# A change to a kernel

A Trainium2 kernel in raw Bass. Each change is traced through the code before it is run; then its result is given, and at the end why.

## The inputs

From the reference program:

~~~python
kernel_name = 'mk_prb_d2_jaxref_r8_a6a3e3'
~~~

The reference program's inputs, by name, type and shape:

~~~text
L0_attn_u: float32 [4, 256, 512]
L0_attn_Lambda_ri: float32 [64, 2]
L0_attn_p_ri: float32 [64, 2]
L0_attn_q_ri: float32 [64, 2]
L0_attn_Vc_ri: float32 [64, 64, 2]
L0_attn_Ct_ri: float32 [1, 64, 2]
L0_attn_Bp: float32 [64, 1]
L0_attn_D: float32 [1]
L0_attn_log_step: float32 [1]
L0_ffn_W_gate: float32 [1376, 512]
L0_ffn_W_up: float32 [1376, 512]
L0_ffn_W_down: float32 [512, 1376]
L1_attn_wq: float32 [512, 6144]
L1_attn_wkv: float32 [512, 8256]
L1_attn_wo: float32 [4096, 512]
L1_ffn_W_base: float32 [512, 512]
L1_ffn_b_base: float32 [512]
L1_ffn_W_gate: float32 [8, 512]
L1_ffn_W_thr: float32 [512]
L1_ffn_b_thr: float32 [1]
L1_ffn_A_w: float32 [8, 16, 512]
L1_ffn_B_w: float32 [8, 512, 16]
~~~

## The kernel

This version passes the check below. Parts that the changes do not touch are left out, as marked.

~~~python
from contextlib import ExitStack
import concourse.bass as bass
from concourse import mybir
P = 128
F32 = mybir.dt.float32
F32R = mybir.dt.float32r
ALU = mybir.AluOpType
ACT = mybir.ActivationFunctionType
AX_X = mybir.AxisListType.X
BATCH, SEQ, DM = 4, 256, 512
TOK = BATCH * SEQ
NT = TOK // P
# ... lines 13 to 21 left out
HEADS, DH = 32, 128
QK_SCALE = float(192) ** -0.5
GH = 4
NG = HEADS // GH
PAIRS = GH * BATCH
# ... lines 27 to 38 left out
EVACUATED = P2, P4, P5, P3
# ... lines 40 to 47 left out
    steps = []
    for word in text.split():
        kind, rest = word[0], word[1:].split(".")
        if kind in "PLQM":
# ... lines 52 to 114 left out
def is_long(step):
    return step[0] == "P" and step[2] in EVACUATED or step[0] == "Q" and step[2] in (P4, P5, P3)
# ... lines 117 to 134 left out
LAST_SPLITS = [task for task in SPLITS if task[0] == "form" and task[1] < GH or task[0] == "wv" and task[1] == 1
# ... lines 136 to 145 left out
BLOCKS = 4
def matmul3(nc, out, w_hi, w_lo, x_hi, x_lo, first, last):
    nc.tensor.matmul(out, w_hi, x_hi, start=first, stop=False)
    nc.tensor.matmul(out, w_hi, x_lo, start=False, stop=False)
    return nc.tensor.matmul(out, w_lo, x_hi, start=False, stop=last)
def as_f32(ap):
    return ap.bitcast(F32)
def layer0(nc, sem, shared, ins, ffn_sb, token_sb, expert_sb, small_sb, mix_sb):
    acc, xT_hi, xT_lo, ident, ident_dram, banks, y_done = shared
# ... lines 155 to 261 left out
    F_PLACE = {P1: 0, P2: 1, P6: 2, P3: 3, P7: 4, P4: 5, P5: 6}
# ... lines 263 to 265 left out
    def f_product(f, i):
        return NP * (f - ND) + F_ORDER.index(i) + 1
# ... lines 268 to 275 left out
    def f_bank(f, i):
        if i in F_SHORT:
            return SHORT_BANKS[(len(F_SHORT) * (f - ND) + F_SHORT.index(i)) % 3]
# ... lines 279 to 446 left out
    def scalar_program(act, ahead):
# ... lines 448 to 454 left out
        def xT_evac(n, bank):
            act.wait_ge(xT_done, n + 1)
            t = n % NT
            nc.scalar.activation(xT_hi[:, :, t * P:(t + 1) * P],
                                 banks[:, bank, :].rearrange("p (k n) -> p k n", k=KD),
                                 ACT.Copy).then_inc(xT_hi_done, 1)
        def keep_last(tiles, bank, first):
            for t in tiles:
                act.wait_ge(xT_lo_done, t + 1)
                nc.scalar.activation(xT_last[:, t * P:(t + 1) * P], banks[:, bank + t - first, (KD - 1) * P:],
                                     ACT.Copy).then_inc(xT_kept, 1)
# ... lines 466 to 469 left out
        def h_hi(f, bank):
            act.wait_ge(h_done, f + 1)
            nc.scalar.activation(hT_hi[:, f], banks[:, bank], ACT.Copy).then_inc(h_hi_done, 1)
        def x_copy(t):
            act.wait_ge(xT_lo_done, t + 1)
            nc.scalar.activation(xh_f[:, t, 2 * P:], banks[:, D + t, 0:2 * P], ACT.Copy).then_inc(x_copied, 1)
        def b1_copy(t):
            act.wait_ge(xT_lo_done, TH + t + 1)
            nc.scalar.activation(b1_f[:, t, :], banks[:, D + t, 0:2 * P], ACT.Copy).then_inc(b1_copied, 1)
        def mixed_f_evac(t):
            act.wait_ge(f_mixed, t + 1)
            nc.scalar.activation(tF_hi[:, :, t * P:(t + 1) * P], mixed_f[:, t % 2], ACT.Copy).then_inc(f_mixed_hi, 1)
        def form_hi_part(f, part):
            stage = gu_stage[:, f % 2].rearrange("p m (i c) n -> p m i c n", i=2)
            src, first, end, last = {BY_RAW: (stage[:, 0], 0, 2, P2), BY_S2: (stage[:, 0, 0:1], 2, 3, P6),
                                     BY_S3: (stage[:, 1], 4, 6, P4), BY_S1: (s1[:, :].unsqueeze(1), 6, 7, P5),
                                     BY_S4: (stage[:, 0, 1:2], 3, 4, P3)}[part]
            if f > ND:
                act.wait_ge(f_prod, f_product(f - 1, last))
# ... lines 489 to 492 left out
            nc.scalar.activation(form_hi[:, first:end], src, ACT.Copy).then_inc(f_hi_done, 1)
        def copy_p1(f):
# ... lines 495 to 497 left out
            nc.scalar.activation(p1, banks[:, f_bank(f, P1)], ACT.Copy).then_inc(f_copied, 1)
# ... lines 499 to 522 left out
        def second_hi(chunks):
            for c in chunks:
                act.wait_ge(g_done, NF)
                act.wait_ge(wd_used, c + 1)
                nc.scalar.activation(hT_hi[:, c], hF[:, c], ACT.Copy).then_inc(h_hi_done, 1)
        def hg_copy(tiles):
            for t in tiles:
                act.wait_ge(base_done, t + 1)
                nc.scalar.activation(hg[:, t, :], banks[:, linear_bank(t) + 1, DM - CUT:WC - CUT],
                                     ACT.Copy).then_inc(hg_done, 1)
        def mixed_evac(t):
            act.wait_ge(x_mixed, t + 1)
            nc.scalar.activation(tT_hi[:, :, t * P:(t + 1) * P], mixed[:, t % 2], ACT.Copy).then_inc(mixed_hi_done, 1)
# ... lines 536 to 539 left out
        def hwT_evac(half):
            act.wait_ge(hwT_done, half + 1)
            nc.scalar.activation(hwT[2 * half][:, :], banks[:, D, :].rearrange("p (t n) -> p t n", t=TH),
                                 ACT.Copy).then_inc(hwT_hi_done, 1)
        sqrt_var(0)
        act.wait_ge(gate_loaded, 16)
        nc.scalar.activation(gu_hi[:, 0, 0], gu_stage[:, 0, 0], ACT.Copy).then_inc(gate_hi_done, 1)
# ... lines 547 to 583 left out
        nc.scalar.activation(toep_hi[:, :], s4[:, 6, :], ACT.Copy).then_inc(toep_ready, 1)
        second_hi(range(4, NF))
        sqrt_var(2)
        for t in range(TH):
            act.wait_ge(xT_done, NT + t + 1)
            nc.scalar.activation(xh[:, t, 2 * P:], banks[:, G + t, 0:2 * P], ACT.Copy)
# ... lines 590 to 592 left out
        for t in range(TH):
            act.wait_ge(xT_done, NT + TH + t + 1)
            nc.scalar.activation(b1[:, t, :], banks[:, D + t, 0:2 * P], ACT.Copy)
# ... lines 596 to 611 left out
    def vector_program(dve, ahead):
# ... lines 613 to 675 left out
        def mix_f(t):
            t4, t2, t3, t1 = (mixed_f[:, t % 2, 2 * i:2 * i + 2] for i in range(4))
            def wide(ap):
                return ap.rearrange("p (k n) -> p k n", k=2)
            b12, b22 = wide(banks[:, D + t, 0:2 * P]), wide(banks[:, D + t, 2 * P:])
# ... lines 681 to 684 left out
            nc.vector.tensor_tensor(t1, b12, wide(xh_f[:, t, 2 * P:]), ALU.subtract)
            link(nc.vector.tensor_tensor(t4, wide(xh_f[:, t, 0:2 * P]), b12, ALU.add))
            nc.vector.tensor_tensor(t3, b22, wide(b1_f[:, t, :]), ALU.subtract)
# ... lines 688 to 720 left out
        def mix(t):
            two, t3, t1 = mixed[:, t % 2, 0:4], mixed[:, t % 2, 4:6], mixed[:, t % 2, 6:8]
            def wide(ap, n):
# ... lines 724 to 726 left out
            nc.vector.tensor_tensor(t1, wide(banks[:, D + t, 0:2 * P], 2), wide(xh[:, t, 2 * P:], 2), ALU.subtract)
            link(nc.vector.tensor_tensor(t3, wide(banks[:, D + t, 2 * P:], 2), wide(b1[:, t, :], 2), ALU.subtract))
            dve.wait_ge(x_kept, t + 1)
            nc.vector.tensor_tensor(two.rearrange("p (f k) n -> p f (k n)", f=2), wide(xh[:, t, :], 2),
# ... lines 731 to 861 left out
        def gates():
            dve.wait_ge(hg_done, NT)
            logits = hg[:, :, ER:ER + NE]
            def wide(i):
                return gt[:, i, :].unsqueeze(2).broadcast_to([P, NT, NE])
            link(nc.vector.tensor_reduce(gt[:, 2, :], logits, AX_X, ALU.max))
            nc.vector.tensor_tensor(ge, logits, wide(2), ALU.subtract).then_inc(ge_in, 1)
# ... lines 869 to 874 left out
            nc.vector.tensor_tensor(gw, ge, wide(5), ALU.mult)
            link(nc.vector.tensor_scalar(gt[:, 6, :], gt[:, 6, :], MAX_THRESHOLD, None, ALU.mult))
            link(nc.vector.tensor_tensor(gw, gw, wide(6), ALU.subtract))
# ... lines 878 to 883 left out
            link(nc.vector.tensor_tensor(gw, gw, wide(9), ALU.mult))
# ... lines 885 to 972 left out
    def tensor_program(pe, ahead):
# ... lines 974 to 1024 left out
        def f_tile(f):
            for i in F_ORDER:
# ... lines 1027 to 1032 left out
                at = F_PLACE[i]
                for c in range(FT):
                    ins = matmul3(nc, banks[:, bank], form_hi[:, at, c], form_lo[:, at, c],
# ... lines 1036 to 1154 left out
            transposes(NT + t, D + t - TH)
        for n in range(2, NT):
            linear(n)
        pe.wait_ge(base_added, NT - 2)
        ahead(0)
        pe.wait_ge(base_added, NT)
        ahead(1)
        gated_transposes(0)
        ahead(2)
        experts(range(0, 2))
        gated_transposes(1)
        ahead(3)
        experts(range(2, 4))
        ahead(4)
        experts(range(4, 6))
        ahead(5)
        experts(range(6, NT))
    return sync_program, gpsimd_program, scalar_program, vector_program, tensor_program, (h_lo_done, comb_ready, xT_done, moe_added)
def attention(nc, sem, shared, ins, late_sb, lasting_sb, pair_sb, mixed_ready, free):
    acc, xT_hi, xT_lo, ident, _, banks, y_done = shared
    w_qk, w_v, w_o, mask_dram, bounce, out = ins
    v_hi, v_lo, v_full, oT_hi, oT_lo, wo_hi, wo_lo, v_rest = late_sb
    (tT_hi, tT_lo, qT_hi, qT_lo, kT_hi, kT_lo, q_full, k_full, u2, u3, wqk_stage, form_hi, form_lo, s1, vf_hi, vf_lo,
     wvo_stage, mask) = lasting_sb
    prob, probT, pT, pT_hi, pT_lo, top, total, inv, u3v = pair_sb
    HALF_G = GH * DH // 2
    h_lo_done, comb_ready, xT_done, moe_added = free
    LONG, SHORT, S, O = (0, 1), (3, 6, 2), 4, 7
    mask_loaded = sem("mask_loaded")
    qk_loaded = [sem(f"qk_loaded{i}") for i in range(RING)]
    vo_loaded = [sem(f"vo_loaded{i}") for i in range(RING)]
    credit_given = sem("credit_given")
    prep_done = sem("prep_done")
    form_ready = sem("form_ready")
    vo_hi_done = sem("vo_hi_done")
    vo_ready = sem("vo_ready")
    prod_done = sem("prod_done")
    p1_copied = sem("p1_copied")
    mix_done = sem("mix_done")
    PROD0, MIX0 = NP, NM
    qk_hi_done = sem("qk_hi_done")
    v_done = sem("v_done")
    v_copied = sem("v_copied")
    v_split = sem("v_split")
    vprep_done = sem("vprep_done")
    vform_ready = sem("vform_ready")
    vprod_done = sem("vprod_done")
    vp1_copied = sem("vp1_copied")
    vmix_done = sem("vmix_done")
    vhi_done = sem("vhi_done")
    w_done = sem("w_done")
    w_added = sem("w_added")
    s_done = sem("s_done")
    s_top = sem("s_top")
    exp_done = sem("exp_done")
    inv_done = sem("inv_done")
    norm_done = sem("norm_done")
    t_done = sem("t_done")
    block_turned = sem("block_turned")
    bounce_out = sem("bounce_out")
    bounce_in = [sem(f"bounce_in{i}") for i in range(2)]
    pT_hi_done = sem("pT_hi_done")
    pT_ready = sem("pT_ready")
    o_done = sem("o_done")
    oT_hi_done = sem("oT_hi_done")
    oT_ready = sem("oT_ready")
    OT0 = 1
    out_done = sem("out_done")
    wait_passed = sem("wait_passed_2")
    late_oT = [w.rearrange("p i c n -> p (i c n)")[:, 0:PAIRED * TOK].rearrange("p (h t) -> p h t", h=PAIRED)
               for w in (vf_hi, vf_lo)]
    first_wv = [w[:, 1:3].rearrange("p i c n -> p (i c) n") for w in (vf_hi, vf_lo)]
    late_wo = tT_hi[:, 0:PAIRED], tT_lo[:, 0:PAIRED]
    def groups(eng, body):
        body(0, FIRST)
        for g in range(1, NG - 1):
            body(g, MIDDLE)
        body(NG - 1, LAST)
    def head(g, h):
        return g * GH + h
    def products(g, h, i):
        return g * (GH * NP) + h * NP + i + 1 + PROD0
    def mixes(g, h, m):
        return g * (GH * NM) + h * NM + m + MIX0
    def pieces(g, i):
        return g * len(PIECES) + i + 1 + AHEAD_PIECES
    def w_count(g, steps, step):
        before = 0 if steps is FIRST else g * (2 * NT) - NT
        return before + adds(steps).index(step) + 1
    def w_cols(step):
        return step[3] if len(step) > 3 else slice(0, DM)
    def value_products(g, steps, j, i):
        if steps is LAST:
            return g * (2 * NP) + j * len(LAST_VALUES) + LAST_VALUES.index(i) + 1
# ... lines 1249 to 1253 left out
    def value_evacs(g, steps, j, i):
        order = [i for i in EVACUATED if i in LAST_VALUES] if steps is LAST else EVACUATED
        return g * (2 * len(EVACUATED)) + j * len(order) + order.index(i) + 1
    def value_form(i):
        if i in (P5, P3):
            return [w[:, int(i == P5), HALF:].rearrange("p (c n) -> p c n", c=FT) for w in (xT_hi, xT_lo)]
        at = (P1, P6, P7, P2, P4).index(i)
        return vf_hi[:, at], vf_lo[:, at]
# ... lines 1262 to 1265 left out
    def u2v(j):
        return v_rest[:, :, j + 2, HALF_G:]
# ... lines 1268 to 1289 left out
        bank = turn_bank(g, ("P", h, i))
        half = int(i in (P5, P3))
        two, cols = slice(2 * half, 2 * half + 2), slice(half * HALF, (half + 1) * HALF)
        tiles = bank.rearrange("p (b r n) -> p b r n", b=2, r=2)
        if i in (P2, P3):
            return (tiles[:, :, 1], qT_hi[:, two], qT_lo[:, two]), (tiles[:, :, 0], q_full[:, two])
        return (bank, kT_hi[:, cols], kT_lo[:, cols]), (tiles[:, :, 0], k_full[:, two])
    def row_tiles(p):
        yield 0, prob[:, 0:P], banks[:, S + p % 2, 0:P], mask[:, P:2 * P]
        yield 1, prob[:, P:3 * P], banks[:, S + p % 2, 2 * P:4 * P], mask[:, :]
    by_vector, by_tensor = [], []
    for g in range(NG):
        for step in FIRST if g == 0 else LAST if g == NG - 1 else MIDDLE:
            if step[0] == "Z":
                by_vector.append(g * PAIRS + step[1])
            elif step[0] == "T":
                by_tensor.append(g * PAIRS + step[1])
    def bounces(g, n):
        return by_vector.index(g * PAIRS + n)
    def same_side(g, n):
        return [pair for pair in by_vector if pair % 2 == n % 2 and pair <= g * PAIRS + n]
    def landings(g, n):
        return 64 * len(same_side(g, n))
    def is_turned(g, n):
        return g * PAIRS + n in by_tensor
    def turned(g, n):
        return by_tensor.index(g * PAIRS + n) + 1
    def by_block(ap):
        return ap.rearrange("p (b a i) -> p b a i", a=BLOCKS, i=P // BLOCKS)
    def landed(n):
        return pT[:, n % 2].rearrange("p (a b i) -> p b a i", a=BLOCKS, b=3)
    def second_keys(n):
        return landed(n)[:, 2]
    def sync_program(sp):
        def load_qk(g, h):
            if h >= RING:
                sp.wait_ge(form_ready, g * (GH * NP) + (h - 1) * NP)
            sp.dma_start(wqk_stage[:, h % RING], w_qk[head(g, h)]).then_inc(qk_loaded[h % RING], 16)
        def load_vo(g, i, src):
            sp.wait_ge(vo_ready, pieces(g, i) - RING)
            sp.dma_start(wvo_stage[:, i % RING], src).then_inc(vo_loaded[i % RING], 16)
        def source(g, i, task):
            kind, n, h = task
            return w_v[g + (i >= 4), 2 * n + h] if kind == "wv" else w_o[g * GH + n * PAIRED + h]
        def bounce_pair(g, steps, n):
            turn = bounces(g, n)
            sp.wait_ge(block_turned, turn + 1)
            if landings(g, n) > 64:
                sp.wait_ge(bounce_in[n % 2], landings(g, n) - 64)
            sp.dma_start(bounce[n % 2], probT[:, :]).then_inc(bounce_out, 16)
            sp.wait_ge(bounce_out, 16 * (turn + 1))
            if g * PAIRS + n >= 2:
                sp.wait_ge(o_done, g * PAIRS + n - 1)
            side = P // BLOCKS
            for c in range(BLOCKS):
                sp.dma_start(
                    pT[c * side:(c + 1) * side, n % 2].rearrange("j (a n) -> j a n", a=BLOCKS),
                    bounce[n % 2][:, c * 3 * side:(c + 1) * 3 * side].rearrange("(a j) n -> j a n", a=BLOCKS),
                ).then_inc(bounce_in[n % 2], 16)
        def group(g, steps):
            order = LAST_PIECES if steps is LAST else PIECES
            for step in steps:
                kind, n = step[0], step[1]
                if kind == "D":
                    load_vo(g, n, source(g, n if steps is not LAST else 0, order[n]))
                elif kind == "K":
                    load_qk(g, n)
                elif kind == "Z":
                    bounce_pair(g, steps, n)
        sp.wait_ge(credit_given, 1)
        sp.wait_ge(h_lo_done, 2 * NF)
        for h in range(RING):
            sp.dma_start(wqk_stage[:, h], w_qk[h]).then_inc(qk_loaded[h], 16)
        sp.wait_ge(comb_ready, KD + 1)
        sp.wait_ge(xT_done, 2 * NT)
        sp.dma_start(mask[:, :], mask_dram).then_inc(mask_loaded, 16)
        for k in range(AHEAD_PIECES):
            if k >= RING:
                sp.wait_ge(vo_ready, k - RING + 1)
            sp.dma_start(wvo_stage[:, k % RING],
                         w_v[NG, k] if k < 2 else w_v[0, k - 2]).then_inc(vo_loaded[k % RING], 16)
        groups(sp, group)
        ends = [step for step in LAST if step[0:2] == ("W", 2)]
        for step in ends:
            t, part = step[2], w_cols(step)
            sp.wait_ge(w_added, w_count(NG - 1, LAST, step))
            sp.dma_start(out[t * P:(t + 1) * P, part], acc[:, t, part]).then_inc(out_done, 16)
        sp.wait_ge(out_done, 16 * len(ends))
    def prepare(pool, g, h, part):
        stage = wqk_stage[:, h % RING]
        a11, a12, a21, a22 = stage[:, 0, 0:2], stage[:, 0, 2:4], stage[:, 1, 0:2], stage[:, 1, 2:4]
        order = HEAD_BEGIN + HEAD_END
        done = g * (GH * len(order)) + h * len(order)
        def after(what):
            pool.wait_ge(prep_done, done + order.index(what) + 1)
        if part == "scale":
            pool.wait_ge(qk_loaded[h % RING], g * (16 * GH // RING) + 16 * (h // RING + 1))
# ... lines 1387 to 1414 left out
    def prepare_values(pool, turn, c, part, loaded, released, used):
# ... lines 1416 to 1418 left out
        done, ready = turn * len(order), turn * 4
        def after(what):
            pool.wait_ge(vprep_done, done + order.index(what) + 1)
# ... lines 1422 to 1436 left out
        else:
            if part == "V1":
                for i in range(RING):
                    pool.wait_ge(vo_loaded[i], loaded)
                src, at, last = a11, (vf_hi[:, 0, c], vf_lo[:, 0, c]), P1
            elif part == "V24":
                src, at, last = two(wvo_stage[:, 1]), (vf_hi[:, 3:5, c], vf_lo[:, 3:5, c]), P4
            elif part == "V67":
                after("VS2")
                src, at, last = two(wvo_stage[:, 0]), (vf_hi[:, 1:3, c], vf_lo[:, 1:3, c]), P7
            else:
                pool.wait_ge(vo_ready, released)
                cols = slice(HALF + c * HALF_G, HALF + (c + 1) * HALF_G)
                src, at, last = two(wvo_stage[:, 1]), (xT_hi[:, 0:2, cols], xT_lo[:, 0:2, cols]), P3
            if used is not None:
                pool.wait_ge(vprod_done, used + last)
            elif last in (P7, P3):
                pool.wait_ge(v_done, BATCH)
            pool.sem_inc(wait_passed, 1)
            nc.gpsimd.tensor_scalar(at[0], src, 1.0, 1.0, ALU.mult, ALU.mult).then_inc(vprep_done, 1)
            after(part)
            add(at[1], src, as_f32(at[0]), ALU.subtract).then_inc(vform_ready, 1)
# ... lines 1459 to 1461 left out
    def gpsimd_ahead(pool, part):
        if part == 0:
            for what in HEAD_BEGIN + HEAD_END:
                prepare(pool, 0, 0, what)
# ... lines 1466 to 1470 left out
    def gpsimd_program(pool):
        for kind, n, what in AHEAD_SPLITS:
            if kind == "form":
                prepare(pool, 0, n, what)
            elif kind == "wv":
                prepare_values(pool, 0, n, what, 32, 3, None)
            else:
                pool.wait_ge(v_copied, n + 1)
                nc.gpsimd.tensor_tensor(v_lo[:, n, 0:HALF_G], v_rest[:, 0, n, 0:HALF_G],
                                        as_f32(v_hi[:, n, 0:HALF_G]), ALU.subtract).then_inc(v_split, 1)
        def group(g, steps):
            order = LAST_PIECES if steps is LAST else PIECES
            loads = 16 * len(PIECES) // RING
            for kind, n, what in LAST_SPLITS if steps is LAST else SPLITS:
                if kind == "form":
                    prepare(pool, g, n, what)
                    continue
                if kind == "wv":
                    i = order.index((kind, n, 0))
                    used = g * (2 * NP) + (NP if n == 0 else -NP) + 1
                    prepare_values(pool, 2 * g + (1 if n else 2), n, what,
# ... lines 1492 to 1494 left out
                i = order.index((kind, n, what))
                pool.wait_ge(vo_loaded[i % RING], g * loads + 16 * (i // RING + 1 + AHEAD_PIECES // RING))
                if n and steps is LAST:
                    pool.wait_ge(prod_done, products(g, GH - 1, P3))
                    hi, lo = late_wo[0][:, what], late_wo[1][:, what]
                else:
                    if n or steps is not FIRST:
                        pool.wait_ge(w_done, w_count(g, steps, ("W", n, NT - 1)))
                    hi, lo = wo_hi[:, what], wo_lo[:, what]
                pool.sem_inc(wait_passed, 1)
                split_piece(pool, i, hi, lo, g * len(WO) + WO.index((kind, n, what)) + 1 + RING)
        groups(pool, group)
    def copy_p1(act, g, h, bank):
        act.wait_ge(prod_done, products(g, h, P1))
        act.wait_ge(mix_done, mixes(g, h - 1, C22))
        nc.scalar.activation(u3[:, :], bank, ACT.Copy).then_inc(p1_copied, 1)
    def qk_evac_hi(act, g, steps, h, i):
        (src, hi, _), (src_full, full) = evacuated(g, h, i)
        act.wait_ge(mix_done, mixes(g, h, {P2: C11, P4: C21, P5: C22, P3: C12}[i]))
        if h or steps is not FIRST:
            act.wait_ge(s_done, g * PAIRS + h * BATCH - (2 if i in (P2, P4) else 0))
        nc.scalar.activation(full, src_full, ACT.Copy)
        nc.scalar.activation(hi, src, ACT.Copy).then_inc(qk_hi_done, 1)
    def qk_evac_lo(dve, g, steps, h, i):
        (src, hi, lo), _ = evacuated(g, h, i)
        dve.wait_ge(qk_hi_done, g * (4 * GH) + 4 * h + EVACUATED.index(i) + 1)
        nc.vector.tensor_tensor(lo, src, as_f32(hi), ALU.subtract).then_inc(mix_done, 1)
    def combine(dve, g, steps, h, i):
        bank = turn_bank(g, ("P", h, i))
        dve.wait_ge(prod_done, products(g, h, i))
        if i == P6:
            dve.wait_ge(p1_copied, g * GH + h + 1)
            nc.vector.tensor_tensor(u2[:, :], u3[:, :], bank, ALU.add).then_inc(mix_done, 1)
        elif i == P2:
            nc.vector.tensor_tensor(bank, u3[:, :], bank, ALU.add).then_inc(mix_done, 1)
        elif i == P7:
            dve.wait_ge(mix_done, mixes(g, h, U2))
            nc.vector.tensor_tensor(u3[:, :], u2[:, :], bank, ALU.add).then_inc(mix_done, 1)
        elif i == P4:
            dve.wait_ge(mix_done, mixes(g, h, U3))
            nc.vector.tensor_tensor(bank, u3[:, :], bank, ALU.subtract).then_inc(mix_done, 1)
        elif i == P5:
            nc.vector.tensor_tensor(u2[:, :], u2[:, :], bank, ALU.add).then_inc(mix_done, 1)
# ... lines 1538 to 1541 left out
    def product(pe, g, h, i, bank):
# ... lines 1543 to 1546 left out
        pe.wait_ge(form_ready, g * (GH * NP) + h * NP + i + 1)
        for c in range(FT):
            ins = matmul3(nc, bank, form_hi[:, i, c], form_lo[:, i, c],
                          right[0][:, k0 + c, cols], right[1][:, k0 + c, cols], c == 0, c == FT - 1)
        ins.then_inc(prod_done, 1)
    def wait_turn(pe, g, step):
        long = is_long(step)
        n = place[user(g, step)] - len(LONG if long else SHORT)
        if n < 0:
            return
        kind, at, *what = users[long][n]
        steps = FIRST if at == 0 else LAST if at == NG - 1 else MIDDLE
        freed = {P6: U2, P2: C11_LO, P7: U3, P4: C21_LO, P5: C22_LO, P3: C12_LO}
        if kind == "W":
            pe.wait_ge(w_added, w_count(at, steps, ("W", *what)))
        elif kind == "V":
            pe.wait_ge(v_copied, what[0] + 1)
        elif kind == "Q" and what[1] == P1:
            pe.wait_ge(vp1_copied, at * 2 + what[0] + 1)
        elif kind == "Q":
            pe.wait_ge(vmix_done, value_mixes(at, steps, what[0], freed[what[1]]))
        elif what[0] == P1:
            pe.wait_ge(p1_copied, at + 1)
        else:
            pe.wait_ge(mix_done, mixes(0, at, freed[what[0]]))
    def first_values(pe, b):
        step = ("V", b)
        wait_turn(pe, 0, step)
        for r in range(2):
            cols = slice((2 * b + r) * P, (2 * b + r + 1) * P)
            for k in range(KD):
                ins = matmul3(nc, two(turn_bank(0, step))[:, r], xT_hi[:, k, cols], xT_lo[:, k, cols],
                              first_wv[0][:, k], first_wv[1][:, k], k == 0, k == KD - 1)
        ins.then_inc(v_done, 1)
    def first_values_evac(act, b):
        act.wait_ge(v_done, b + 1)
        bank = two(turn_bank(0, ("V", b)))
        nc.scalar.activation(v_full[:, b, 0:HALF_G], bank[:, 1], ACT.Copy)
        nc.scalar.activation(v_rest[:, 0, b, 0:HALF_G], bank[:, 0], ACT.Copy)
        nc.scalar.activation(v_hi[:, b, 0:HALF_G], bank[:, 0], ACT.Copy).then_inc(v_copied, 1)
    def value_product(pe, g, steps, j, i):
        step = ("Q", j, i)
        left, k0, half = {P1: ((xT_hi, xT_lo), 0, 0), P6: ((tT_hi, tT_lo), FT, 0), P2: ((xT_hi, xT_lo), FT, 0),
                          P7: ((tT_hi, tT_lo), 2 * FT, 0), P4: ((tT_hi, tT_lo), 0, 0),
                          P5: ((tT_hi, tT_lo), 3 * FT, 0), P3: ((xT_hi, xT_lo), FT, 1)}[i]
# ... lines 1592 to 1594 left out
        bank = two(turn_bank(g, step))
# ... lines 1596 to 1602 left out
    def value_evac_hi(act, g, steps, j, i):
        bank = two(turn_bank(g, ("Q", j, i)))
        if i == P1:
# ... lines 1606 to 1610 left out
            nc.scalar.activation(two(u3v[:, :]), bank, ACT.Copy).then_inc(vp1_copied, 1)
        elif i in EVACUATED:
            b, cols = value_place(j, i)
            act.wait_ge(vmix_done, value_mixes(g, steps, j, {P2: C11, P4: C21, P5: C22, P3: C12}[i]))
            if i in (P4, P5):
                act.wait_ge(o_done, g * PAIRS + BATCH + b + 1)
            elif steps is not FIRST:
                act.wait_ge(o_done, g * PAIRS - BATCH + b + 1)
            nc.scalar.activation(v_full[:, b, cols], bank[:, 1], ACT.Copy)
            nc.scalar.activation(v_hi[:, b, cols], bank[:, 0], ACT.Copy).then_inc(vhi_done, 1)
# ... lines 1621 to 1625 left out
    def combine_values(dve, g, steps, j, i):
        bank, p1, u2 = two(turn_bank(g, ("Q", j, i))), two(u3v[:, :]), u2v(j)
        dve.wait_ge(vprod_done, value_products(g, steps, j, i))
        if i == P6:
            dve.wait_ge(vp1_copied, g * 2 + j + 1)
            if steps is not FIRST:
                dve.wait_ge(o_done, g * PAIRS - BATCH + j + 3)
# ... lines 1633 to 1680 left out
        else:
            qk_evac_lo(dve, 0, FIRST, 0, P4)
            combine(dve, 0, FIRST, 0, P5)
    def scalar_program(act):
        def group(g, steps):
            for step in steps:
                kind, n = step[0], step[1]
                if kind == "P" and step[2] == P1:
                    copy_p1(act, g, n, turn_bank(g, step))
                elif kind == "P" and step[2] in EVACUATED:
                    qk_evac_hi(act, g, steps, n, step[2])
                elif kind == "Q":
                    value_evac_hi(act, g, steps, n, step[2])
                elif kind == "U":
                    act.wait_ge(t_done, turned(g, n))
                    if n:
                        act.wait_ge(o_done, g * PAIRS + n)
                    nc.scalar.activation(second_keys(n), by_block(banks[:, S + n % 2, 0:3 * P])[:, 2], ACT.Copy)
                    nc.scalar.activation(pT_hi[:, :], banks[:, S + n % 2, 0:2 * P], ACT.Copy).then_inc(pT_hi_done, 1)
                elif kind == "H":
                    act.wait_ge(bounce_in[n % 2], landings(g, n))
                    if g * PAIRS + n:
                        act.wait_ge(o_done, g * PAIRS + n)
                    nc.scalar.activation(by_block(pT_hi[:, :]), landed(n)[:, 0:2], ACT.Copy).then_inc(pT_hi_done, 1)
                elif kind == "X":
                    act.wait_ge(s_top, g * PAIRS + n + 1)
                    for r, pr, _, _ in row_tiles(n):
                        ins = nc.scalar.activation(pr, pr, ACT.Exp, bias=top[:, n % 2, r:r + 1], scale=-1.0,
                                                   accum_out=total[:, n % 2, r:r + 1])
                    ins.then_inc(exp_done, 1)
                elif kind == "R":
                    act.wait_ge(inv_done, g * PAIRS + n + 1)
                    for r, pr, _, _ in row_tiles(n):
                        ins = nc.scalar.activation(pr, pr, ACT.Copy, scale=inv[:, n % 2, r:r + 1])
                    ins.then_inc(norm_done, 1)
                elif kind == "E":
                    act.wait_ge(o_done, g * PAIRS + n + 1)
                    if n in (1, 3) and steps is not FIRST:
                        act.wait_ge(w_done, w_count(g, steps, ("W", 0, 3 if n == 1 else 7)))
                    if n in (9, 11) and steps is LAST:
                        act.wait_ge(vprod_done, value_products(g, steps, 1, P3))
                    elif n in (9, 11):
                        act.wait_ge(w_done, w_count(g, steps, ("W", 1, 3 if n == 9 else 7)))
                    nc.scalar.activation(o_part(steps, n)[0], banks[:, O], ACT.Copy).then_inc(oT_hi_done, 1)
        groups(act, group)
    def vector_program(dve):
        def group(g, steps):
            for step in steps:
                kind, n = step[0], step[1]
                if kind == "S":
                    dve.wait_ge(s_done, g * PAIRS + n + 1)
                    if is_turned(g, n - 1):
                        dve.wait_ge(t_done, turned(g, n - 1))
                    elif n or steps is not FIRST:
                        dve.wait_ge(block_turned, bounces(g, n - 1) + 1)
# ... lines 1736 to 1740 left out
                    ins.then_inc(s_top, 1)
                elif kind == "R":
                    dve.wait_ge(exp_done, g * PAIRS + n + 1)
                    nc.vector.reciprocal(inv[:, n % 2, :], total[:, n % 2, :]).then_inc(inv_done, 1)
                elif kind == "P" and step[2] != P1:
                    combine(dve, g, steps, n, step[2])
                elif kind == "L":
                    qk_evac_lo(dve, g, steps, n, step[2])
                elif kind == "Q" and step[2] != P1:
                    combine_values(dve, g, steps, n, step[2])
                elif kind == "M":
                    value_evac_lo(dve, g, steps, n, step[2])
                elif kind == "W":
                    t, part = step[2], w_cols(step)
                    dve.wait_ge(w_done, w_count(g, steps, step))
                    nc.vector.tensor_tensor(acc[:, t, part], acc[:, t, part], turn_bank(g, step)[:, part],
                                            ALU.add).then_inc(w_added, 1)
                elif kind == "Z":
                    dve.wait_ge(norm_done, g * PAIRS + n + 1)
                    if bounces(g, n):
                        dve.wait_ge(bounce_out, 16 * bounces(g, n))
                    nc.vector.transpose(probT[:, :], prob[:, :].rearrange("p (b c n) -> p c b n", b=3,
                                                                          c=BLOCKS)).then_inc(block_turned, 1)
                elif kind == "U":
                    dve.wait_ge(pT_hi_done, g * PAIRS + n + 1)
                    nc.vector.tensor_tensor(pT_lo[:, :], banks[:, S + n % 2, 0:2 * P],
                                            as_f32(pT_hi[:, :]), ALU.subtract).then_inc(pT_ready, 1)
                elif kind == "H":
                    dve.wait_ge(pT_hi_done, g * PAIRS + n + 1)
                    nc.vector.tensor_tensor(by_block(pT_lo[:, :]), landed(n)[:, 0:2], by_block(as_f32(pT_hi[:, :])),
                                            ALU.subtract).then_inc(pT_ready, 1)
                elif kind == "E":
                    hi, lo = o_part(steps, n)
                    dve.wait_ge(oT_hi_done, g * (PAIRS // 2) + n // 2 + 1)
                    nc.vector.tensor_tensor(lo, banks[:, O], as_f32(hi), ALU.subtract).then_inc(oT_ready, 1)
        dve.wait_ge(mask_loaded, 16)
        groups(dve, group)
    def tensor_program(pe):
        def group(g, steps):
            order = LAST_PIECES if steps is LAST else PIECES
            for step in steps:
                kind, n = step[0], step[1]
                if kind == "P":
                    wait_turn(pe, g, step)
                    product(pe, g, n, step[2], turn_bank(g, step))
                elif kind == "Q":
                    value_product(pe, g, steps, n, step[2])
                elif kind == "W":
                    t = step[2]
                    wait_turn(pe, g, step)
                    pe.wait_ge(vo_ready, pieces(g, order.index(("wo", n - 1, PAIRED - 1)) if n else -1))
                    pe.wait_ge(oT_ready, g * (PAIRS // 2) + BATCH * n - 1 + (t >= TH) + OT0)
                    late = n == 2 and steps is LAST
                    left, right = (late_oT, late_wo) if late else ((oT_hi, oT_lo), (wo_hi, wo_lo))
                    cols = slice(t * P, (t + 1) * P)
                    for k in range(PAIRED):
                        part = w_cols(step)
                        ins = matmul3(nc, turn_bank(g, step)[:, part], left[0][:, k, cols], left[1][:, k, cols],
                                      right[0][:, k, part], right[1][:, k, part], k == 0, k == PAIRED - 1)
                    ins.then_inc(w_done, 1)
                elif kind == "S":
                    h, b = n // BATCH, n % BATCH
                    if b % 2 == 0:
                        pe.wait_ge(qk_hi_done, g * (4 * GH) + 4 * h + (4 if b else 2))
                    if n == 1 and steps is FIRST:
                        pe.wait_ge(moe_added, NT)
                    if is_turned(g, n - 2):
                        pe.wait_ge(pT_ready, g * PAIRS + n - 1)
                    elif n >= 2 or steps is not FIRST:
                        pe.wait_ge(s_top, g * PAIRS + n - 1)
                    keys = slice(b * SEQ, (b + 1) * SEQ)
                    nc.tensor.matmul(banks[:, S + n % 2, 0:P], q_full[:, b], k_full[:, b], start=True, stop=True)
                    scores = banks[:, S + n % 2, 2 * P:4 * P]
                    nc.tensor.matmul(scores, qT_hi[:, b], kT_hi[:, keys], start=True, stop=False)
                    by_lo = [(qT_lo[:, b], kT_hi[:, keys]), (qT_hi[:, b], kT_lo[:, keys])]
                    first, second = by_lo if b < 2 else by_lo[::-1]
                    nc.tensor.matmul(scores, *first, start=False, stop=False)
                    if b % 2 == 0:
                        pe.wait_ge(mix_done, mixes(g, h, C12_LO if b else C21_LO))
                    nc.tensor.matmul(scores, *second, start=False, stop=True).then_inc(s_done, 1)
                elif kind == "T":
                    pe.wait_ge(norm_done, g * PAIRS + n + 1)
                    for block in range(3):
                        part = slice(block * P, (block + 1) * P)
                        ins = nc.tensor.transpose(banks[:, S + n % 2, part], prob[:, part], ident[:, :])
                    ins.then_inc(t_done, 1)
                elif kind == "O":
                    h, b = n // BATCH % GH, n % BATCH
                    pe.wait_ge(pT_ready, g * PAIRS + n + 1)
# ... lines 1830 to 1834 left out
                    elif h == PAIRED:
                        pe.wait_ge(vmix_done, value_mixes(g, steps, b % 2, lo_done))
                    if n % 2 == 0:
                        pe.wait_ge(oT_ready, g * (PAIRS // 2) + n // 2 + OT0)
                    cols = slice(b % 2 * SEQ, (b % 2 + 1) * SEQ)
                    d = slice(h * DH, (h + 1) * DH)
                    matmul3(nc, banks[:, O, cols], v_hi[:, b, d], v_lo[:, b, d], pT_hi[:, :], pT_lo[:, :],
                            True, False)
                    ins = nc.tensor.matmul(banks[:, O, cols.start + P:cols.stop], v_full[:, b, d], second_keys(n),
                                           start=False, stop=True)
                    ins.then_inc(o_done, 1)
        groups(pe, group)
    def credits(dve):
        dve.sem_inc(prod_done, PROD0)
        dve.sem_inc(mix_done, MIX0)
        dve.sem_inc(oT_ready, OT0)
        dve.sem_inc(credit_given, 1)
    return (sync_program, gpsimd_program, scalar_program, vector_program, tensor_program,
            gpsimd_ahead, scalar_ahead, vector_ahead, tensor_ahead, credits)
def build(nc, x, w_gu, w_down, lam, p_ri, q_ri, ct, vc, bp, d_skip, log_step, om_rows, om_cols, tables,
          w_comb, b_base, b_thr, w_expb, w_qk, w_v, w_o, identity, mask, out):
    bounce = nc.dram_tensor("bounce", (2, P, 3 * P), F32, kind="Internal").ap()
    with ExitStack() as ctx:
        def place(stack, *tensors):
            return [stack.enter_context(nc.sbuf_tensor(name, shape, dt)) for name, shape, dt in tensors]
        def split(name, shape):
            return (f"{name}_hi", shape, F32R), (f"{name}_lo", shape, F32R)
        def sem(name):
            return ctx.enter_context(nc.semaphore(name))
        def line_up(name):
            start = -(-nc.sbuf_base // 32) * 32
            place(ctx, (name, [P, -start % LINE // 4], F32))
        (ident,) = place(ctx, ("ident", [P, P], F32))
        small_sb = place(ctx, ("sm", [NS, 12], F32),
                         ("ex", [NS, 4], F32), ("exi", [NS, 1], mybir.dt.int32), ("bb", [NS, 8], F32),
                         ("vv", [NS, 16], F32), ("dsk", [P, 2], F32), ("st", [P, TH, 6], F32),
                         ("mv", [P, TH, 2], F32), ("ln", [P, 4, TH], F32), ("gt", [P, 10, NT], F32))
        line_up("before_acc")
        acc, xT_hi, xT_lo = place(ctx, ("acc", [P, NT, DM], F32), *split("xT", [P, KD, TOK]))
        with ExitStack() as late:
            late_sb = place(late, *split("v", [P, BATCH, GH * DH]), ("v_full", [P, BATCH, GH * DH], F32),
                            *split("oT", [P, PAIRED, TOK]), *split("wo", [P, PAIRED, DM]))
        with ExitStack() as late:
            _, v_rest = place(late, ("v_skip", [P, BATCH, GH * DH], F32), ("v_rest", [P, 2, BATCH, GH * DH], F32))
# ... lines 1879 to 1881 left out
        wc_sb = place(ctx, *split("wc", [P, KD, WC]), ("rest", [P, 3 * BATCH * GH * DH - 2 * KD * WC], F32))
        expert_sb = wc_sb[0:2] + place(ctx, *split("wb", [P, DM]), ("s4", [P, 8, DM], F32),
                                       *split("hwT", [P, TH, P])) + [
                v[:, :, GH * DH // 2:GH * DH // 2 + P] for v in late_sb[0:2]]
# ... lines 1886 to 1909 left out
            (b1,) = place(mixing, ("b1", [P, TH, 2 * P], F32))
        lasting_sb = tT_sb + place(ctx, *split("qT", [P, BATCH, P]), *split("kT", [P, TOK]),
                           ("q_full", [P, BATCH, P], F32), ("k_full", [P, BATCH, P], F32), ("u2", [P, HALF], F32),
                           ("u3", [P, HALF], F32), ("wqk_stage", [P, RING, 2, KD, DH], F32),
                           *split("form", [P, NP, FT, P]), ("s1", [P, FT, P], F32),
                           *split("vf", [P, 5, FT, GH * DH // 2]), ("wvo_stage", [P, RING, DM], F32),
                           ("mask", [P, 2 * P], F32))
        with ExitStack() as mixing:
            (mixed,) = place(mixing, ("mixed", [P, 2, 2 * KD, P], F32))
        pair_sb = place(ctx, ("prob", [P, 3 * P], F32), ("probT", [P, 3 * P], F32),
                        ("pT", [P, 2, 3 * P], F32), *split("pT", [P, 2 * P]), ("top", [P, 2, 2], F32), ("total", [P, 2, 2], F32),
                        ("inv", [P, 2, 2], F32), ("u3v", [P, DM], F32))
        banks = ctx.enter_context(nc.psum_tensor("banks", [P, 8, DM], F32))
        shared = (acc, xT_hi, xT_lo, ident, identity, banks, sem("y_done"))
        mixed_ready = sem("mixed_ready")
        (sync_0, gpsimd_0, scalar_0, vector_0, tensor_0, free) = layer0(
            nc, sem, shared, (x, w_gu, w_down, lam, p_ri, q_ri, ct, vc, bp, d_skip, log_step, om_rows, om_cols,
                              tables, w_comb, b_base, b_thr, w_expb), ffn_sb, (*token_sb, xT_last), expert_sb,
            (*root_sb, *small_sb),
            (mixed, *tT_sb, b1, mixed_ready))
        (sync_1, gpsimd_1, scalar_1, vector_1, tensor_1, gpsimd_ahead, scalar_ahead, vector_ahead, tensor_ahead,
         credits) = attention(nc, sem, shared, (w_qk, w_v, w_o, mask, bounce, out), (*late_sb, v_rest), lasting_sb, pair_sb,
                              mixed_ready, free)
        block = ctx.enter_context(nc.Block())
        @block.sync
        def _(sp):
            sync_0(sp)
            sync_1(sp)
        @block.gpsimd
        def _(pool):
            gpsimd_0(pool, lambda part: gpsimd_ahead(pool, part))
            gpsimd_1(pool)
        @block.scalar
        def _(act):
            scalar_0(act, lambda part: scalar_ahead(act, part))
            scalar_1(act)
        @block.vector
        def _(dve):
            credits(dve)
            vector_0(dve, lambda part: vector_ahead(dve, part))
            vector_1(dve)
        @block.tensor
# ... lines 1952 to 1954 left out
def constants():
# ... lines 1956 to 1962 left out
    turn = 2 * np.pi * (half[:, None] * np.arange(DM)[None, :] % DM) / DM
    cos, sin = np.cos(turn), np.sin(turn)
# ... lines 1965 to 1967 left out
    mask = np.zeros((P, 2 * P), np.float32)
    mask[:, P:][np.triu_indices(P, 1)] = NEG
    return {"om_rows": om_rows, "om_cols": om_cols, "tables": tables, "identity": np.eye(P, dtype=np.float32),
            "mask": mask}
def layout(a):
# ... lines 1973 to 1975 left out
    def values(w):
        half = GH * DH // 2
        blocks = np.pad(w, ((0, 0), (0, half))).reshape(KD, P, 2 * NG + 1, half)
        out = np.zeros((NG + 1, 4, P, GH * DH), np.float32)
        for n in range(NG):
            for c in range(FT):
                for m in range(2):
                    out[n, 2 * c + m] = blocks[c + FT * m, :, 2 * n + 1:2 * n + 3].reshape(P, GH * DH)
        for m in range(2):
            out[NG, m] = blocks[FT * m:FT * m + 2, :, 0].transpose(1, 0, 2).reshape(P, GH * DH)
# ... lines 1986 to 1992 left out
    return {
# ... lines 1994 to 2001 left out
        "w_qk": np.stack([chunks(wq, HEADS), chunks(wk, HEADS)], axis=2),
        "w_v": values(wv),
        "w_o": a["L1_attn_wo"].reshape(HEADS, DH, DM),
    }
ORDER = ["x", "w_gu", "w_down", "lam", "p_ri", "q_ri", "ct", "vc", "bp", "d_skip", "log_step", "om_rows", "om_cols",
         "tables", "w_comb", "b_base", "b_thr", "w_expb", "w_qk", "w_v", "w_o", "identity", "mask"]
def kernel(**inputs):
# ... lines 2009 to 2014 left out
    for name in ORDER:
        arrays[f"in_{name}"] = np.ascontiguousarray(data[name])
        args.append(nc.dram_tensor(f"in_{name}", arrays[f"in_{name}"].shape, F32, kind="ExternalInput").ap())
    out = nc.dram_tensor("out", (TOK, DM), F32, kind="ExternalOutput").ap()
# ... lines 2019 to 2021 left out
~~~

## The check

Each version is built for the chip and then run in the instruction-level simulator with its race detector on. The run must end, and the outputs must be finite and agree with the reference within bounds. A version can fail by a data race, a semaphore race, a deadlock, NaN or inf, wrong values, a read of memory that it has not written, or a refusal by the build. The simulator fills memory that was never written with NaN and refuses most reads of bytes that still belong to an earlier tile.

## Change 1, to the kernel above

~~~diff
--- before.py
+++ after.py
@@ -1193,6 +1193,7 @@
     mix_done = sem("mix_done")
     PROD0, MIX0 = NP, NM
     qk_hi_done = sem("qk_hi_done")
+    qk_full_done = sem("qk_full_done")
     v_done = sem("v_done")
     v_copied = sem("v_copied")
     v_split = sem("v_split")
@@ -1513,8 +1514,8 @@
         act.wait_ge(mix_done, mixes(g, h, {P2: C11, P4: C21, P5: C22, P3: C12}[i]))
         if h or steps is not FIRST:
             act.wait_ge(s_done, g * PAIRS + h * BATCH - (2 if i in (P2, P4) else 0))
-        nc.scalar.activation(full, src_full, ACT.Copy)
         nc.scalar.activation(hi, src, ACT.Copy).then_inc(qk_hi_done, 1)
+        nc.scalar.activation(full, src_full, ACT.Copy).then_inc(qk_full_done, 1)
     def qk_evac_lo(dve, g, steps, h, i):
         (src, hi, lo), _ = evacuated(g, h, i)
         dve.wait_ge(qk_hi_done, g * (4 * GH) + 4 * h + EVACUATED.index(i) + 1)
@@ -1568,6 +1569,8 @@
         elif what[0] == P1:
             pe.wait_ge(p1_copied, at + 1)
         else:
+            if what[0] in EVACUATED:
+                pe.wait_ge(qk_full_done, 4 * at + EVACUATED.index(what[0]) + 1)
             pe.wait_ge(mix_done, mixes(0, at, freed[what[0]]))
     def first_values(pe, b):
         step = ("V", b)
@@ -1801,7 +1804,7 @@
                 elif kind == "S":
                     h, b = n // BATCH, n % BATCH
                     if b % 2 == 0:
-                        pe.wait_ge(qk_hi_done, g * (4 * GH) + 4 * h + (4 if b else 2))
+                        pe.wait_ge(qk_full_done, g * (4 * GH) + 4 * h + (4 if b else 2))
                     if n == 1 and steps is FIRST:
                         pe.wait_ge(moe_added, NT)
                     if is_turned(g, n - 2):
~~~

### Trace

1. The diff, hunk by hunk.
   - A new semaphore `qk_full_done`.
   - `qk_evac_hi`: the `hi` copy now comes first and increments `qk_hi_done`. The `full` copy follows and increments `qk_full_done`. Both read one PSUM bank. They write qT_hi/kT_hi and q_full/k_full.
   - `wait_turn`: for a previous user that is a P step in EVACUATED, a wait `qk_full_done >= 4*at + index + 1` is added.
   - Step "S" on the tensor queue: its wait moves from `qk_hi_done` to `qk_full_done`, same number.

2. Semaphore counts. Each `qk_evac_hi` call gives one increment to each semaphore, four per head in the order P2, P4, P5, P3. For g=0, h=0, "S" with b=0 waits for 2 and with b=2 for 4. For g=1, h=0 these are 18 and 20. For g=7, h=3 they are 7·16+12+2=126 and 128, and the total is 32·4=128. All are reachable. Only ScalarE increments the new semaphore, so no other increment can meet its waits.

3. Do the "S" matmuls still see finished hi tiles? ScalarE's queue is strict FIFO and `hi` now stands before `full`; the old form likewise relied on the later copy's increment to cover the earlier copy. `q_full[:, b]` and `k_full[:, b]` are written by the copy that increments the awaited semaphore. For b=0, count 2 covers P2 and P4; for b=2, count 4 covers P5 and P3. This closes.

4. Can the next head overwrite `full` too early? Both copies still stand below `act.wait_ge(s_done, g * PAIRS + h * BATCH - (2 if i in (P2, P4) else 0))`. For h=1, P2 waits for 2 and P5 waits for 4. Swapping the two copies below that wait loses nothing. This closes.

5. Is the PSUM bank reused while `full` still reads it? The release after P2 was `mix_done` at C11_LO, which follows `qk_hi_done` only. Now `full` may be outstanding then. The added wait covers it: `at` is used as a global head in `mixes(0, at, ...)`, and `4 * at + EVACUATED.index(...) + 1` uses the same numbering. For head 0, P2 it asks 1; for head 5, P3 it asks 24. That is exactly the matching copy. Every long step that goes through `wait_turn` meets it; the call for Q is in left-out lines. The added wait creates no visible cycle, since the `full` copy waits on nothing after `hi`.

6. What does VectorE do between the two copies? `qk_evac_lo` has
   `dve.wait_ge(qk_hi_done, g * (4 * GH) + 4 * h + EVACUATED.index(i) + 1)`
   then `tensor_tensor(lo, src, as_f32(hi), ALU.subtract)`, with `src` in that bank. Before, the increment sat on the second copy, so both ScalarE reads of the bank were ahead of the VectorE read. Now it fires after the first, and `full` reads the bank next.

7. Addresses for g=0, h=0, P2: `src` is `tiles[:, :, 1]`, `src_full` is `tiles[:, :, 0]`, both views of the same long bank, all 128 partitions. For P4, `src` is the whole bank and `full` reads part of it. Does anything order VectorE's read with ScalarE's `full` read? `qk_evac_lo` names only `qk_hi_done`, and `qk_evac_hi` has no wait between its copies. `qk_full_done` is awaited only by the tensor queue in the diff. So nothing orders them.

8. Does a read against a read matter? As bytes, no. For PSUM, the Trainium skill's page on the Partial Sum Buffer says that ScalarE and VectorE on one bank and quadrant together raise `PSUM_COLLISION`, reads against reads included, disjoint columns too, and readers mostly get wrong data. Both instructions become ready at the end of the `hi` copy, so an overlap is natural whenever VectorE is waiting at the L step. It recurs at later evacuations too.

9. Doubt about the checker: `hg_copy` reads the second linear bank after `base_done`, and VectorE may read that bank for its add; the lines that decide this are left out. It does not show that concurrent reads are tolerated. Other printed evacuations (`value_evac_hi`, step "U") put the signalling copy last, consistent with an exclusive bank.

10. Other effects: hi and lo are computed from unchanged bank data, so values in a byte-only model stay right. No new memory is read before it is written.

11. Weighing: counts, reuse and operand writes close. The remaining fault is the unordered pair ScalarE `full` copy and VectorE `lo` subtraction on one bank, first met at head 0's P2. The forecast is a PSUM bank conflict, with a pass as the alternative if the detector does not count two reads.

Verdict before the run: it fails with a data race (chance of passing: 36 in 100).

### Result

The version failed with a data race.

~~~text
PsumBankConflict: PSUM bank conflict (core 0): DVE READ(banks) and the earlier Activation READ(banks) both use PSUM bank 1, partitions 0-31, and nothing orders them: the earlier instruction is Activation instruction #178 and engine DVE is only synchronized with Activation instructions through #177.
Prior Instruction I-4556 : ACT Activation out=[dt.float32@q_full_set:[[512, 128], [1, 256]]] in=[dt.float32@banks_set+512:[[4096, 128], [256, 2], [1, 128]], 0, 1, 0] func=ActivationFunctionType.Copy  update:S[qk_full_done]++1
Current Instruction I-7458 : DVE TensorTensor wait:S[qk_hi_done]>=1 out=[dt.float32r@qT_lo_set:[[512, 128], [1, 256]]] in=[dt.float32@banks_set+640:[[4096, 128], [256, 2], [1, 128]], dt.float32@qT_hi_set:[[512, 128], [1, 256]]] op=AluOpType.subtract  update:S[mix_done]++1
~~~

## Why change 1 failed

Another version passed the same check. Against the failing version (the hunks that bear on the fault; 9 others are left out):

~~~diff
--- before.py
+++ after.py
@@ -1193,7 +1193,6 @@
     mix_done = sem("mix_done")
     PROD0, MIX0 = NP, NM
     qk_hi_done = sem("qk_hi_done")
-    qk_full_done = sem("qk_full_done")
     v_done = sem("v_done")
     v_copied = sem("v_copied")
     v_split = sem("v_split")
@@ -1514,8 +1510,8 @@
         act.wait_ge(mix_done, mixes(g, h, {P2: C11, P4: C21, P5: C22, P3: C12}[i]))
         if h or steps is not FIRST:
             act.wait_ge(s_done, g * PAIRS + h * BATCH - (2 if i in (P2, P4) else 0))
+        nc.scalar.activation(full, src_full, ACT.Copy)
         nc.scalar.activation(hi, src, ACT.Copy).then_inc(qk_hi_done, 1)
-        nc.scalar.activation(full, src_full, ACT.Copy).then_inc(qk_full_done, 1)
     def qk_evac_lo(dve, g, steps, h, i):
         (src, hi, lo), _ = evacuated(g, h, i)
         dve.wait_ge(qk_hi_done, g * (4 * GH) + 4 * h + EVACUATED.index(i) + 1)
@@ -1569,8 +1565,6 @@
         elif what[0] == P1:
             pe.wait_ge(p1_copied, at + 1)
         else:
-            if what[0] in EVACUATED:
-                pe.wait_ge(qk_full_done, 4 * at + EVACUATED.index(what[0]) + 1)
             pe.wait_ge(mix_done, mixes(0, at, freed[what[0]]))
     def first_values(pe, b):
         step = ("V", b)
@@ -1804,7 +1799,7 @@
                 elif kind == "S":
                     h, b = n // BATCH, n % BATCH
                     if b % 2 == 0:
-                        pe.wait_ge(qk_full_done, g * (4 * GH) + 4 * h + (4 if b else 2))
+                        pe.wait_ge(qk_hi_done, g * (4 * GH) + 4 * h + (4 if b else 2))
                     if n == 1 and steps is FIRST:
                         pe.wait_ge(moe_added, NT)
                     if is_turned(g, n - 2):
~~~

PSUM bank × 32-partition quadrant must not be accessed by two engines without an order, reads included. This rule comes from the Trainium skill's PSUM page and from the message. In `qk_evac_hi` the failing version puts `.then_inc(qk_hi_done, 1)` on the `hi` copy and issues the `full` copy after it. `qk_evac_lo` waits only for `qk_hi_done`, here `>=1`, then reads `src` from the same bank.

The message shows this for head 0, P2. I-4556 is Activation #178, the `full` copy at `banks_set+512`. I-7458 is the subtraction at `banks_set+640`, 128 elements further in bank 1. DVE is synchronized only through #177. `qk_full_done` is awaited only by the tensor queue, and nothing carries it on to VectorE before this read.

The repair puts the `full` copy first and the incrementing `hi` copy last. With ScalarE in FIFO order, `qk_hi_done` then stands behind both reads. The waits on `qk_full_done` go back to `qk_hi_done` or disappear. This cures the pair. The 9 hunks left out of the diff are not printed, so nothing is said of them here; the printed ones are enough to order this pair.

A chip is exposed too (not run). The page measured ScalarE-read with VectorE-read on one bank and quadrant as `PSUM_COLLISION` on 20 of 20 executes with overlapping streams, readers mostly getting wrong data. Here VectorE may start while the `full` copy runs.

The trace in hindsight. The forecast was right, by the right cause. Steps 6 and 7 decided it: the increment fires before the `full` read, and no wait orders VectorE behind it. Step 8 supplied the read-against-read rule.

Step 5 is false in "Every long step that goes through `wait_turn` meets it": `if n < 0: return` skips it, and a displaced Q user takes another branch. Only a displaced P step in EVACUATED meets it. Its values 1 and 24 recount correctly, as do 18, 20, 126 and 128 in step 2.

The result settles the doubt in steps 9 and 11: the detector does count two reads. Step 9 rested on left-out lines for `hg_copy`, and step 5 left the Q call open. No second fault was named.

To carry over. When a change reorders copies out of one PSUM bank or moves an increment between them, check that the semaphore the other engine awaits stands behind the last access to that bank, or that each later access itself waits for that engine. Treat a ScalarE read against a VectorE read as a conflict, even at different columns.
